# A change to a kernel

A Trainium2 kernel in Tile for eight cores. Each change is traced through the code before it is run; then its result is given, and at the end why.

## The inputs

From the reference program:

~~~python
kernel_name = 'mk_xattn_ffn_d1_seqx_r4_b8bc81'
~~~

The reference program's inputs, by name, type and shape, before any split over the cores:

~~~text
x: bfloat16 [8, 112, 1024]
ctx_4096: bfloat16 [8, 375, 1024]
L0_xattn_Wq: bfloat16 [1024, 4096]
L0_xattn_Wk: bfloat16 [1024, 512]
L0_xattn_Wv: bfloat16 [1024, 512]
L0_xattn_Wo: bfloat16 [4096, 1024]
L0_ffn_gate_w: bfloat16 [1024, 8]
L0_ffn_up_w: bfloat16 [1024, 2048]
L0_ffn_down_w: bfloat16 [2048, 1024]
L0_ffn_fc1_w: bfloat16 [1024, 512]
L0_ffn_fc2_w: bfloat16 [512, 1024]
L0_ffn_expert_w: bfloat16 [512, 512]
L0_ffn_ln_gamma: bfloat16 [1024]
L0_ffn_ln_beta: bfloat16 [1024]
~~~

## The kernel

This version passes the check below.

~~~python
import contextlib
import ml_dtypes
import numpy as np
import concourse.bass as bass
import concourse.tile as tile
from concourse import mybir
from concourse.libnrt import (
    PhysicalAddress,
    TRN2_NUM_CORES_PER_NODE,
    get_dma_mask_from_physical,
    logical_to_physical_core_id,
)
from concourse.kernels.custom_comms.operand import DstId, remote_transfer
BF = mybir.dt.bfloat16
F32 = mybir.dt.float32
ACTF = mybir.ActivationFunctionType
ALU = mybir.AluOpType
AX = mybir.AxisListType
D = 1024
NT = 112
NC_ = 375
KV = NT + NC_
KVP = 512
H2 = NT // 2
EPS = 1e-5
CN = (128, 128, 119, NT)
CS = (0, 128, 256, NC_)
def input_shard_spec():
    pair = ("core_a", "core_b")
    return {
        "x": (pair, None, None),
        "ctx_4096": (pair, None, None),
        "L0_xattn_Wq": (None, "hbm"),
        "L0_xattn_Wk": (None, "hbm"),
        "L0_xattn_Wv": (None, "hbm"),
        "L0_xattn_Wo": ("hbm", None),
    }
def _arm_info(arm):
    rank = arm.logical % 8
    first = arm.logical - rank
    phys = [
        logical_to_physical_core_id(
            (first + r) % TRN2_NUM_CORES_PER_NODE, arm.node_id_4, trn_type="TRN2"
        )
        for r in range(8)
    ]
    return rank, phys
def _engines(ps, pd, n=16):
    mask = get_dma_mask_from_physical(ps, pd)
    mine = [e for e in range(16) if mask >> e & 1][:n]
    return sum(1 << e for e in mine), len(mine)
def kernel(tc, ins, outs):
    nc = tc.nc
    x_in, ctx_in = ins["x"], ins["ctx_4096"]
    wq_in, wk_in, wv_in, wo_in = (ins["L0_xattn_" + n] for n in ("Wq", "Wk", "Wv", "Wo"))
    f = {n: ins["L0_ffn_" + n] for n in ("gate_w", "up_w", "down_w", "fc1_w", "fc2_w", "expert_w", "ln_gamma", "ln_beta")}
    out = outs[0]
    ET = mybir.EngineType
    ident_d = nc.inline_tensor(np.eye(128).astype(ml_dtypes.bfloat16), name="ident_table")
    nc.scalar.preload_act_table_set("natural_log_exp_and_others")
    with (
        tc.sbuf_pool(name="w", bufs=1) as wp,
        tc.sbuf_pool(name="work", bufs=2) as sp,
        tc.psum_pool(name="psc", bufs=2) as p_sc,
        tc.psum_pool(name="pav", bufs=2) as p_av,
        tc.psum_pool(name="psum", bufs=1) as p_sum,
        tc.psum_pool(name="pmm", bufs=3) as p_mm,
        tc.tile_pool(name="dram", bufs=1, space=bass.MemoryType.DRAM) as dp,
    ):
        def pers(name, shape, dt=BF, tag=None):
            return wp.tile(shape, dt, name=name, tag=tag or name)
        ident = pers("ident", [128, 128])
        ones = pers("ones", [128, 128])
        onesm = pers("onesm", [128, 128])
        xin = pers("xin", [NT, 2, D])
        craw = [[pers(f"craw0{c}", [128, D], tag=f"CR{c}")[0:CN[c]] for c in range(3)], []]
        wkv = pers("wkv", [128, 2, 8, 256], tag="WKV")
        wk, wv = wkv[:, 0], wkv[:, 1]
        wq = [pers("wq0", [128, 8, 1024], tag="W1"), pers("wq1", [128, 8, 1024], tag="W2")]
        wo = [pers("wo0", [128, 16, 512]), pers("wo1", [128, 16, 512])]
        up = [pers("up0", [128, 8, 1024]), pers("up1", [128, 8, 1024])]
        hTb = [pers("hT0", [128, 8, KVP], tag="HT0"), pers("hT1", [128, 8, NC_])]
        hT = [[h[:, :, CS[c]:CS[c] + CN[c]] for c in range(3)] for h in hTb]
        xT = pers("xT", [128, 8, 2, NT])
        q0 = pers("q0", [128, 2, 8, NT])
        q1 = pers("q1", [128, 2, 2, 8, H2])
        kT = [pers("kT_0", [128, 2, KV]), pers("kT_1", [128, 2, KV])]
        v = [pers("v_0", [128, 4, 256]), pers("v_1", [128, 4, 256])]
        a0 = pers("a0", [128, 16, NT])
        a1 = [pers("a1p", [128, 16, H2]), pers("a1o", [128, 16, H2])]
        part = [pers(f"part{t}", [128, 8, H2]) for t in range(2)]
        recv = [pers(f"recv{t}", [128, 8, H2]) for t in range(2)]
        own0 = pers("own0", [128, 8, H2], F32)
        rng = pers("rng", [1, 2, 8], F32)
        gamma = pers("gamma", [H2, D])
        beta = pers("beta", [H2, D])
        epst = pers("epst", [128, 1], F32)
        gate = pers("gate", [128, 8, 8])
        exw = pers("exw", [128, 4, 512])
        HALVES, WHOLE = [slice(0, 512), slice(512, D)], [slice(0, D)]
        groups = [(0, 0, H2, WHOLE), (1, 0, H2, HALVES)]
        gath = [[dp.tile([8, g[2], p.stop - p.start], BF, name=f"gath{i}{j}") for j, p in enumerate(g[3])]
                for i, g in enumerate(groups)]
        dma = nc.sync.dma_start
        wkr = wk_in.rearrange("(k p) n -> p k n", p=128)
        adma = nc.scalar.dma_start
        adma(out=craw[0][0], in_=ctx_in[0, 0:CN[0], :])
        adma(out=ident[:], in_=ident_d[:])
        adma(out=craw[0][1], in_=ctx_in[0, 128:128 + CN[1], :])
        adma(out=wk, in_=wkr)
        pid = nc.sync.partition_id()
        pid_a = nc.scalar.partition_id()
        own = (pid & 1) * H2
        oth = H2 - own
        dma(out=xin[0:H2], in_=x_in[:, bass.ds(oth, H2), :].rearrange("b s d -> s b d"))
        dma(out=xin[H2:NT], in_=x_in[:, bass.ds(own, H2), :].rearrange("b s d -> s b d"))
        dma(out=craw[0][2], in_=ctx_in[0, 256:256 + CN[2], :])
        dma(out=wv, in_=wv_in.rearrange("(k p) n -> p k n", p=128))
        wqv = wq_in.rearrange("(k p) n -> p k n", p=128)
        for i in range(4):
            dma(out=wq[0][:, :, i * 256:(i + 1) * 256], in_=wqv[:, :, i * 256:(i + 1) * 256])
        nc.gpsimd.memset(epst[:], EPS)
        nc.gpsimd.memset(ones[:], 1.0)
        nc.gpsimd.memset(onesm[:], 1.0 / D)
        mm = nc.tensor.matmul
        def rstd_of(mv, n):
            rstd = sp.tile([n, 1], F32, name="rstd", tag="rstd")
            nc.scalar.activation(rstd[:], mv[:, 1:2], ACTF.Ln, bias=epst[0:n], scale=1.0)
            nc.scalar.activation(rstd[:], rstd[:], ACTF.Exp, scale=-0.5)
            return rstd
        def aggr(st, n):
            mv = sp.tile([n, 2], F32, name="mv", tag="mv")
            nc.vector.bn_aggr(mv[:], st[:].rearrange("p a b -> p (a b)"))
            return mv
        xn, ln1 = [], {}
        def ln1_stats(b):
            st = sp.tile([NT, 2, 6], F32, name="st", tag="bnst")
            for i in range(2):
                nc.vector.bn_stats(st[:, i, :], xin[:, b, i * 512:(i + 1) * 512])
            ln1[b] = aggr(st, NT)
        def ln1_norm(b):
            mv = ln1[b]
            rstd = rstd_of(mv, NT)
            t = sp.tile([NT, D], BF, name=f"xn{b}", tag="xn", bufs=3)
            nc.vector.tensor_scalar(t[:], xin[:, b, :], mv[:, 0:1], rstd[:], op0=ALU.subtract, op1=ALU.mult)
            xn.append(t)
        evac_turn = [0]
        early = [True]
        def evac(dst, src):
            evac_turn[0] ^= 1
            if evac_turn[0] or early[0]:
                nc.scalar.copy(dst, src)
            else:
                nc.vector.tensor_copy(dst, src)
        def ctx_transpose(b, c):
            def go():
                ps = p_mm.tile([128, 8, 128], BF, name="tps", tag="mm")
                n = CN[c]
                for k in range(8):
                    nc.tensor.transpose(ps[:, k, 0:n], craw[b][c][:, k * 128:(k + 1) * 128], ident[0:n, 0:n])
                if (b, c) in ((0, 0), (0, 1)):
                    nc.vector.tensor_copy(hT[b][c], ps[:, :, 0:n])
                else:
                    evac(hT[b][c], ps[:, :, 0:n])
            return go
        def x_transpose(b):
            def go():
                ps = p_mm.tile([128, 8, 128], BF, name="tps", tag="mm")
                for k in range(8):
                    nc.tensor.transpose(ps[:, k, 0:NT], xn[b][:, k * 128:(k + 1) * 128], ident[0:NT, 0:NT])
                nc.vector.tensor_copy(xT[:, :, b, :], ps[:, :, 0:NT])
            return go
        def k_ctx(b, c):
            def go():
                ps = p_mm.tile([128, 2, 128], F32, name="kps", tag="mm")
                n = CN[c]
                for h in range(2):
                    for k in range(8):
                        mm(ps[:, h, 0:n], wk[:, k, h * 128:(h + 1) * 128], hT[b][c][:, k, :], start=(k == 0), stop=(k == 7))
                evac(kT[b][:, :, c * 128:c * 128 + n], ps[:, :, 0:n])
            return go
        def k_x(h):
            def go():
                ps = p_mm.tile([128, 2, NT], F32, name="kxps", tag="mm")
                for k in range(8):
                    mm(ps[:].rearrange("p b n -> p (b n)"), wk[:, k, h * 128:(h + 1) * 128],
                       xT[:, k].rearrange("p b n -> p (b n)"), start=(k == 0), stop=(k == 7))
                nc.vector.tensor_copy(kT[0][:, h, NC_:KV], ps[:, 0, :])
                nc.scalar.copy(kT[1][:, h, NC_:KV], ps[:, 1, :])
            return go
        def v_proj(b, c):
            def go():
                ps = p_mm.tile([128, 512], F32, name="vps", tag="mm")
                n = CN[c]
                for k in range(8):
                    lhs = hT[b][c][:, k, :] if c < 3 else xT[:, k, b, :]
                    mm(ps[0:n, 0:256], lhs, wv[:, k, :], start=(k == 0), stop=(k == 7))
                evac(v[b][0:n, c, :], ps[0:n, 0:256])
            return go
        SC = float(1.0 / np.sqrt(128.0))
        def q_proj(kv, g):
            def go():
                ps = p_mm.tile([128, 2, 2, NT], F32, name="qps", tag="mm")
                for i in range(2):
                    for k in range(8):
                        mm(ps[:, i].rearrange("p b n -> p (b n)"), wq[kv][:, k, (g + i) * 128:(g + i + 1) * 128],
                           xT[:, k].rearrange("p b n -> p (b n)"), start=(k == 0), stop=(k == 7))
                nc.vector.tensor_scalar(q0[:, kv, g:g + 2, :], ps[:, :, 0, :], SC, None, op0=ALU.mult)
                nc.scalar.mul(
                    q1[:, kv, :, g:g + 2, :].rearrange("p t g n -> p g t n"),
                    ps[:, :, 1, :].rearrange("p g (t n) -> p g t n", t=2), SC)
            return go
        def q_early(g):
            def go():
                ps = p_mm.tile([128, 2, 168], F32, name="qps", tag="mm")
                for i in range(2):
                    for k in range(8):
                        mm(ps[:, i], wq[1][:, k, (g + i) * 128:(g + i + 1) * 128],
                           xT[:, k].rearrange("p b n -> p (b n)")[:, 0:168], start=(k == 0), stop=(k == 7))
                nc.vector.tensor_scalar(q0[:, 1, g:g + 2, :], ps[:, :, 0:NT], SC, None, op0=ALU.mult)
                nc.scalar.mul(q1[:, 1, 0, g:g + 2, :], ps[:, :, NT:168], SC)
            return go
        def q_late(g):
            def go():
                ps = p_mm.tile([128, 4, H2], F32, name="qps", tag="mm")
                for i in range(4):
                    for k in range(8):
                        mm(ps[:, i], wq[1][:, k, (g + i) * 128:(g + i + 1) * 128], xT[:, k, 1, H2:NT],
                           start=(k == 0), stop=(k == 7))
                nc.scalar.mul(q1[:, 1, 1, g:g + 4, :], ps[:], SC)
            return go
        GW = 4 * NT
        agroups = []
        for kv in range(2):
            for h in (0, 4):
                agroups.append((0, kv, q0[:, kv, h:h + 4, :].rearrange("p g n -> p (g n)"),
                                a0[:, kv * 8 + h:kv * 8 + h + 4, :].rearrange("p g n -> p (g n)")))
        for t in range(2):
            for kv in range(2):
                agroups.append((1, kv, q1[:, kv, t].rearrange("p g n -> p (g n)"),
                                a1[t][:, kv * 8:(kv + 1) * 8, :].rearrange("p g n -> p (g n)")))
        att = [{} for _ in agroups]
        def stage_s(g, c):
            b, kv, q, _ = agroups[g]
            A = att[g]
            n = CN[c]
            if c == 0:
                A["pT"] = sp.tile([128, 4, GW], BF, name="pT", tag="pT")
                A["acc"] = sp.tile([128, 512], BF, name="acc", tag="acc")
            ps = p_sc.tile([128, GW], F32, name="sps", tag="sc")
            mm(ps[0:n], kT[b][:, kv, CS[c]:CS[c] + n], q, start=True, stop=True)
            nc.scalar.activation(A["pT"][0:n, c, :], ps[0:n], ACTF.Exp)
            if c:
                acc = A["acc"][0:n, 0:GW]
                nc.vector.tensor_tensor(acc, A["pT"][0:n, 0, :] if c == 1 else acc, A["pT"][0:n, c, :], op=ALU.add)
        def stage_sum(g):
            A = att[g]
            ps = p_sum.tile([128, GW], F32, name="sumps", tag="sum")
            mm(ps[:], ones[:], A["acc"][:, 0:GW], start=True, stop=True)
            A["r"] = sp.tile([128, GW], F32, name="rsum", tag="rsum")
            nc.scalar.activation(A["r"][:], ps[:], ACTF.Ln)
            nc.scalar.activation(A["r"][:], A["r"][:], ACTF.Exp, scale=-1.0)
            nc.vector.tensor_reduce(rng[:, 0, g:g + 1], ps[0:1], axis=AX.X, op=ALU.max)
            nc.vector.tensor_reduce(rng[:, 1, g:g + 1], ps[0:1], axis=AX.X, op=ALU.min)
        def stage_v(g, c):
            b, kv, _, dst = agroups[g]
            A = att[g]
            n = CN[c]
            if c == 0:
                A["av"] = p_av.tile([128, GW], F32, name="avps", tag="av")
            mm(A["av"][:], v[b][0:n, c, kv * 128:(kv + 1) * 128], A["pT"][0:n, c, :], start=(c == 0), stop=(c == 3))
            if c == 3:
                nc.vector.tensor_tensor(dst, A["av"][:], A["r"][:], op=ALU.mult)
        BIG = 1e20
        def flag_of(b):
            sl = slice(4 * b, 4 * b + 4)
            ok = sp.tile([1, 4], F32, name="ok", tag="ok")
            bad = sp.tile([1, 1], mybir.dt.int32, name="bad", tag="bad")
            nc.vector.tensor_scalar(ok[:], rng[:, 0, sl], BIG, None, op0=ALU.is_le)
            nc.vector.scalar_tensor_tensor(ok[:], rng[:, 1, sl], 1.0 / BIG, ok[:], op0=ALU.is_ge, op1=ALU.mult)
            nc.vector.tensor_reduce(ok[:, 0:1], ok[:], axis=AX.X, op=ALU.min)
            nc.vector.tensor_scalar(bad[:], ok[:, 0:1], 0.5, None, op0=ALU.is_lt)
            return bad
        def again_if(b, bad):
            rv = nc.values_load(bad[0:1, 0:1], engines=(ET.PE, ET.Activation, ET.DVE), min_val=0, max_val=1)
            with tc.If(rv > 0):
                fb = sp.tile([128, 4, GW], BF, name="fb", tag="pT")
                flat = fb[:].rearrange("p a b -> p (a b)")
                pr, pt, dg = flat[:, 0:512], flat[:, 512:1024].rearrange("p (a b) -> p a b", a=4), flat[:, 1024:1152]
                nc.vector.memset(pr[:, KV:KVP], 0.0)
                m = NT
                for _, kv, q, dst in agroups[4 * b:4 * b + 4]:
                    for j in range(4):
                        ps = p_mm.tile([128, 512], F32, name="fps", tag="mm")
                        mm(ps[0:m, 0:KV], q[:, j * m:(j + 1) * m], kT[b][:, kv, :], start=True, stop=True)
                        st = sp.tile([128, 3], F32, name="fst3", tag="fst3")
                        nc.vector.tensor_reduce(st[0:m, 0:1], ps[0:m, 0:KV], axis=AX.X, op=ALU.max, negate=True)
                        nc.scalar.activation(pr[0:m, 0:KV], ps[0:m, 0:KV], ACTF.Exp, bias=st[0:m, 0:1], scale=1.0,
                                             accum_out=st[0:m, 1:2])
                        nc.vector.reciprocal(st[0:m, 2:3], st[0:m, 1:2])
                        nc.vector.tensor_scalar(dg[0:m, 0:m], ident[0:m, 0:m], st[0:m, 2:3], None, op0=ALU.mult)
                        ps = p_mm.tile([128, 4, 128], F32, name="fpt", tag="mm")
                        for c in range(4):
                            mm(ps[:, c, 0:m], pr[0:m, CS[c]:CS[c] + 128], dg[0:m, 0:m], start=True, stop=True)
                        nc.scalar.copy(pt[:, :, 0:m], ps[:, :, 0:m])
                        ps = p_mm.tile([128, 128], F32, name="fav", tag="mm")
                        for c in range(4):
                            n = CN[c]
                            mm(ps[:, 0:m], v[b][0:n, c, kv * 128:(kv + 1) * 128], pt[0:n, c, 0:m], start=(c == 0), stop=(c == 3))
                        nc.vector.tensor_copy(dst[:, j * m:(j + 1) * m], ps[:, 0:m])
        wo_t = {}
        def wo_both(c):
            def go():
                if c % 4 == 0:
                    wo_t[0] = p_mm.tile([128, 4, NT], F32, name="wops", tag="mm")
                ps = wo_t[0]
                for h in range(16):
                    mm(ps[:, c % 4, :], wo[c // 4][:, h, (c % 4) * 128:(c % 4 + 1) * 128], a0[:, h, :],
                       start=(h == 0), stop=False, skip_group_check=True)
                mm(ps[:, c % 4, H2:NT], xin[:, 0, c * 128:(c + 1) * 128], ident[0:NT, H2:NT],
                   start=False, stop=True, skip_group_check=True)
                if c % 4 == 3:
                    nc.vector.tensor_copy(part[0][:, c - 3:c + 1, :], ps[:, :, 0:H2])
                    nc.scalar.copy(own0[:, c - 3:c + 1, :], ps[:, :, H2:NT])
            return go
        def wo_peer(c):
            def go():
                if c == 0:
                    wo_t[1] = p_mm.tile([128, 8, H2], F32, name="wop", tag="mm")
                ps = wo_t[1]
                for h in range(16):
                    mm(ps[:, c, :], wo[c // 4][:, h, (c % 4) * 128:(c % 4 + 1) * 128], a1[0][:, h, :],
                       start=(h == 0), stop=(h == 15))
                if c == 7:
                    evac(part[1][:], ps[:])
            return go
        ffn = {0: {}, 1: {}}
        down = [None, None]
        def wo_own(c):
            def go():
                if c == 0:
                    wo_t[2] = p_mm.tile([128, 8, H2], F32, name="woo", tag="mm")
                ps = wo_t[2]
                for h in range(16):
                    mm(ps[:, c, :], wo[c // 4][:, h, (c % 4) * 128:(c % 4 + 1) * 128], a1[1][:, h, :],
                       start=(h == 0), stop=False)
                mm(ps[:, c, :], xin[:, 1, c * 128:(c + 1) * 128], ident[0:NT, H2:NT], start=False, stop=True)
                if c == 7:
                    S = ffn[1]
                    S["x2"] = sp.tile([128, 8, H2], BF, name="x2", tag="x2")
                    S["sq"] = sp.tile([128, 8, H2], BF, name="sq", tag="sq")
                    nc.vector.tensor_tensor(S["x2"][:], ps[:], recv[1][:], op=ALU.add)
                    nc.vector.tensor_tensor(S["sq"][:], S["x2"][:], S["x2"][:], op=ALU.mult)
            return go
        def x2_first():
            S = ffn[0]
            S["x2"] = sp.tile([128, 8, H2], BF, name="x2", tag="x2")
            S["sq"] = sp.tile([128, 8, H2], BF, name="sq", tag="sq")
            nc.gpsimd.tensor_tensor(S["x2"][:], own0[:], recv[0][:], op=ALU.add)
            nc.gpsimd.tensor_tensor(S["sq"][:], S["x2"][:], S["x2"][:], op=ALU.mult)
        def ln2(t):
            S = ffn[t]
            def go():
                ps = p_mm.tile([128, 2, H2], F32, name="lnps", tag="mm")
                for i, s in enumerate((S["x2"], S["sq"])):
                    for k in range(8):
                        mm(ps[:, i, :], onesm[:], s[:, k, :], start=(k == 0), stop=(k == 7))
                mean = sp.tile([128, H2], F32, name="mean", tag="mean")
                var = sp.tile([128, H2], F32, name="var", tag="var")
                yc = sp.tile([128, 8, H2], F32, name="yc", tag="yc", bufs=1)
                nc.vector.tensor_copy(mean[:], ps[:, 0, :])
                nc.vector.tensor_tensor(var[:], mean[:], mean[:], op=ALU.mult)
                nc.vector.tensor_tensor(var[:], ps[:, 1, :], var[:], op=ALU.subtract)
                nc.vector.tensor_scalar(var[:], var[:], 0.0, None, op0=ALU.max)
                nc.scalar.activation(var[:], var[:], ACTF.Ln, bias=epst[:], scale=1.0)
                nc.scalar.activation(var[:], var[:], ACTF.Exp, scale=-0.5)
                nc.vector.tensor_tensor(yc[:], S["x2"][:], mean[:].unsqueeze(1).to_broadcast([128, 8, H2]), op=ALU.subtract)
                S["yT"] = sp.tile([128, 8, H2], BF, name="yT", tag="yT")
                nc.vector.tensor_tensor(S["yT"][:], yc[:], var[:].unsqueeze(1).to_broadcast([128, 8, H2]), op=ALU.mult)
            return go
        tail = [{} for _ in groups]
        def x2_rows(gi):
            t, lo, n, _ = groups[gi]
            G = tail[gi]
            def unit(i):
                def go():
                    if i == 0:
                        G["xb"] = sp.tile([n, D], BF, name="xb", tag="xn", bufs=3)
                    ps = p_sum.tile([n, 512], F32, name="x2ps", tag="sum")
                    for c in range(4):
                        mm(ps[:, c * 128:(c + 1) * 128], ffn[t]["x2"][:, i * 4 + c, lo:lo + n], ident[:], start=True, stop=True)
                    nc.vector.tensor_tensor(G["xb"][:, HALVES[i]], ps[:], beta[0:n, HALVES[i]], op=ALU.add)
                return go
            return [unit(i) for i in range(2)]
        def ffn_units(t):
            S = ffn[t]
            def gate_u():
                ps = p_mm.tile([H2, 8], F32, name="gps", tag="mm")
                for k in range(8):
                    mm(ps[:], S["yT"][:, k, :], gate[:, k, :], start=(k == 0), stop=(k == 7))
                top = sp.tile([H2, 8], F32, name="top", tag="top")
                nc.vector.max(top[:], ps[:])
                rw = sp.tile([H2, 1], F32, name="rw", tag="rw")
                nc.vector.tensor_tensor(rw[:], top[:, 0:1], top[:, 1:2], op=ALU.add)
                dg = sp.tile([H2, H2], BF, name="rwd", tag="rwd")
                nc.vector.tensor_scalar(dg[:], ident[0:H2, 0:H2], rw[:], None, op0=ALU.mult)
                S["dg"] = dg
            def fc1_u():
                ps = p_mm.tile([128, 4, H2], F32, name="f1ps", tag="mm")
                for m in range(4):
                    for k in range(8):
                        mm(ps[:, m, :], fc1[:, k, m * 128:(m + 1) * 128], S["yT"][:, k, :], start=(k == 0), stop=(k == 7))
                z = sp.tile([128, 4, H2], BF, name="z", tag="z")
                nc.scalar.copy(z[:], ps[:])
                S["z"] = z
            hid = S["hid"] = sp.tile([128, 16, H2], BF, name="hid", tag="hid")
            def up_u(j):
                def go():
                    ps = p_mm.tile([128, 4, H2], F32, name="ups", tag="mm")
                    for m in range(4):
                        for k in range(8):
                            lo = (j % 2) * 512 + m * 128
                            mm(ps[:, m, :], up[j // 2][:, k, lo:lo + 128], S["yT"][:, k, :],
                               start=(k == 0), stop=(k == 7))
                    r = sp.tile([128, 4, H2], BF, name="relu", tag="relu")
                    nc.scalar.activation(r[:], ps[:], ACTF.Relu)
                    nc.vector.tensor_tensor(hid[:, j * 4:(j + 1) * 4, :], r[:], r[:], op=ALU.mult)
                return go
            def bc_u():
                ps = p_mm.tile([128, H2], F32, name="bcps", tag="mm")
                mm(ps[:], ones[0:H2, :], S["dg"][:], start=True, stop=True)
                bc = sp.tile([128, H2], F32, name="bc", tag="bc")
                nc.vector.tensor_copy(bc[:], ps[:])
                S["bc"] = bc
            def ex_u():
                ps = p_mm.tile([128, 4, H2], F32, name="exps", tag="mm")
                for m in range(4):
                    for k in range(4):
                        mm(ps[:, m, :], exw[:, k, m * 128:(m + 1) * 128], S["z"][:, k, :], start=(k == 0), stop=(k == 3))
                e = sp.tile([128, 4, H2], BF, name="ex", tag="ex")
                nc.vector.tensor_tensor(e[:], ps[:], S["bc"][:].unsqueeze(1).to_broadcast([128, 4, H2]), op=ALU.mult)
                S["ex"] = e
            return dict(gate=gate_u, fc1=fc1_u, up=[up_u(j) for j in range(4)], bc=bc_u, ex=ex_u)
        def tail_units(gi):
            t, lo, n, _ = groups[gi]
            S, G = ffn[t], tail[gi]
            last = gi == len(groups) - 1
            pool, tag = (p_sc, "sc") if gi == 0 else (p_av, "av")
            def down_u(c):
                def go():
                    q = c // 2
                    if c % 2 == 0:
                        G["dps"] = p_mm.tile([128, 2, n], F32, name="dps", tag="mm")
                    ps = G["dps"]
                    for i in range(16):
                        mm(ps[:, c % 2, :], down[c // 4][:, i, (c % 4) * 128:(c % 4 + 1) * 128], S["hid"][:, i, lo:lo + n],
                           start=(i == 0), stop=False)
                    for i in range(4):
                        mm(ps[:, c % 2, :], fc2[:, i, c * 128:(c + 1) * 128], S["ex"][:, i, lo:lo + n], start=False, stop=(i == 3))
                    if c % 2:
                        sT = sp.tile([128, 2, n], BF, name="sT", tag="sT", bufs=4)
                        if not last or c < 7:
                            nc.scalar.copy(sT[:], ps[:])
                        else:
                            nc.vector.tensor_copy(sT[:], ps[:])
                        G["sT", q] = sT
                return go
            def back_u(q):
                def go():
                    i = q // 2
                    if q == 0:
                        G["st"] = sp.tile([n, 4, 6], F32, name="fst", tag="fst")
                    if q % 2 == 0:
                        G["fin", i] = pool.tile([n, 512], F32, name="finps", tag=tag)
                    ps = G["fin", i]
                    c0 = (q % 2) * 256
                    for c in range(2):
                        mm(ps[:, c0 + c * 128:c0 + (c + 1) * 128], G["sT", q][:, c, :], ident[:], start=True, stop=True)
                    nc.vector.bn_stats(G["st"][:, q, :], ps[:, c0:c0 + 256])
                return go
            def fin_u():
                mv = aggr(G["st"], n)
                rstd = rstd_of(mv, n)
                nmr = sp.tile([n, 1], F32, name="nmr", tag="nmr")
                u = pers(f"u{gi}", [128, D], tag=f"CR{gi}")[0:n]
                r = G["res"] = sp.tile([n, D], BF, name="res", tag="res")
                for i, h in enumerate(HALVES):
                    if last and i == 0:
                        nc.vector.scalar_tensor_tensor(u[:, h], G["fin", i][:], mv[:, 0:1], gamma[0:n, h], op0=ALU.subtract, op1=ALU.mult)
                        nc.vector.scalar_tensor_tensor(nmr[:], mv[:, 0:1], -1.0, rstd[:], op0=ALU.mult, op1=ALU.mult)
                        continue
                    if i == 0:
                        nc.vector.scalar_tensor_tensor(nmr[:], mv[:, 0:1], -1.0, rstd[:], op0=ALU.mult, op1=ALU.mult)
                    nc.scalar.activation(u[:, h], G["fin", i][:], ACTF.Identity, bias=nmr[:], scale=rstd[:])
                for i, h in enumerate(HALVES):
                    e = nc.vector if last or i else nc.gpsimd
                    if last and i == 0:
                        e.tensor_scalar(u[:, h], u[:, h], rstd[:], None, op0=ALU.mult)
                    else:
                        e.tensor_tensor(u[:, h], u[:, h], gamma[0:n, h], op=ALU.mult)
                    e.tensor_tensor(r[:, h], u[:, h], G["xb"][:, h], op=ALU.add)
            return [down_u(c) for c in range(8)], [back_u(q) for q in range(4)], fin_u
        GROUPS = [list(range(8))]
        POOL = [mybir.EngineType.Pool]
        NARMS = 4 * TRN2_NUM_CORES_PER_NODE
        coll = contextlib.ExitStack()
        cc = []
        def open_collective():
            cc.append(coll.enter_context(tc.collective(
                replica_groups=GROUPS, shared_outs=[r[:] for r in recv] + [g[:] for gt in gath for g in gt], sems=6)))
        def send_peer(t):
            tcc = cc[0]
            for arm in tc.SwitchCoreId(POOL, n=NARMS):
                rank, phys = _arm_info(arm)
                pd = phys[rank ^ 1]
                mask, n = _engines(phys[rank], pd)
                pa = PhysicalAddress.from_phys(pd)
                tcc.remote_dma_fused([remote_transfer(
                    dst_ids=[DstId(rid=arm.pa.rid, pnc=pa.pnc)], dma_engine_mask=mask,
                    remote_sem=tcc.sems[t].sem, src=part[t][:].rearrange("p a b -> p (a b)"),
                    dst=recv[t][:].rearrange("p a b -> p (a b)"))])
                tcc.wait_inc(tcc.sems[t], n, acquire=[recv[t][:]])
        def send_out(gi):
            tcc = cc[0]
            t, lo, n, pieces = groups[gi]
            res = tail[gi]["res"]
            for arm in tc.SwitchCoreId(POOL, n=NARMS):
                rank, phys = _arm_info(arm)
                for i, p in enumerate(pieces):
                    sem = tcc.sems[2 + gi + i]
                    if rank == 0:
                        total = sum(_engines(phys[r], phys[0])[1] for r in range(1, 8))
                        tcc.wait_inc(sem, total, acquire=[gath[gi][i][:]])
                    else:
                        mask, ne = _engines(phys[rank], phys[0])
                        pa = PhysicalAddress.from_phys(phys[0])
                        tcc.remote_dma_fused([remote_transfer(
                            dst_ids=[DstId(rid=arm.pa.rid, pnc=pa.pnc)], dma_engine_mask=mask,
                            remote_sem=sem.sem, src=res[:, p], dst=gath[gi][i][rank, :, :])])
            nc.sync.dma_start(out=out[t, lo:lo + n, :], in_=res[:])
            ov = out[:].rearrange("(k b) s d -> b k s d", b=2)
            for i, p in enumerate(pieces):
                gv = gath[gi][i][:].rearrange("(k h) s d -> h k s d", h=2)
                nc.sync.dma_start(out=ov[t, :, H2 + lo:H2 + lo + n, p], in_=gv[1], cond=(pid == 0))
                if gi == 0:
                    nc.sync.dma_start(out=ov[t, 1:4, lo:lo + n, p], in_=gv[0, 1:4], cond=(pid == 0))
                else:
                    nc.scalar.dma_start(out=ov[t, 1:4, lo:lo + n, p], in_=gv[0, 1:4], cond=(pid_a == 0))
        with tc.manual_schedule(engines={ET.PE, ET.Activation, ET.DVE}):
            warm = sp.tile([128, 512], BF, name="warm", tag="acc")
            nc.vector.memset(warm[:], 0.0)
            wps = p_mm.tile([128, 512], F32, name="wps", tag="mm")
            for _ in range(5):
                mm(wps[:], warm[:, 0:128], warm[:], start=True, stop=True)
            for c in range(2):
                ctx_transpose(0, c)()
            k_ctx(0, 0)()
            k_ctx(0, 1)()
            ln1_stats(0)
            ctx_transpose(0, 2)()
            ln1_norm(0)
            ln1_stats(1)
            v_proj(0, 0)()
            ln1_norm(1)
            k_ctx(0, 2)()
            v_proj(0, 1)()
            for c in range(3):
                craw[1].append(pers(f"craw1{c}", [128, D], tag=f"CR{c}")[0:CN[c]])
                dma(out=craw[1][c], in_=ctx_in[1, c * 128:c * 128 + CN[c], :])
            x_transpose(0)()
            v_proj(0, 2)()
            x_transpose(1)()
            for i in range(2):
                dma(out=wq[1][:, :, i * 512:(i + 1) * 512], in_=wqv[:, :, 1024 + i * 512:1024 + (i + 1) * 512])
            wov = wo_in.rearrange("(k p) n -> p k n", p=128)
            for i in range(2):
                dma(out=wo[i][:], in_=wov[:, :, i * 512:(i + 1) * 512])
            fc1 = pers("fc1", [128, 8, 512], tag="HT0")
            dma(out=fc1[:], in_=f["fc1_w"].rearrange("(k p) n -> p k n", p=128))
            dma(out=gate[:], in_=f["gate_w"].rearrange("(k p) n -> p k n", p=128))
            upv = f["up_w"].rearrange("(k p) n -> p k n", p=128)
            for i in range(2):
                dma(out=up[i][:], in_=upv[:, :, i * 1024:(i + 1) * 1024])
            dma(out=exw[:], in_=f["expert_w"].rearrange("(k p) n -> p k n", p=128))
            dma(out=gamma[:], in_=f["ln_gamma"][:].unsqueeze(0).to_broadcast([H2, D]))
            dma(out=beta[:], in_=f["ln_beta"][:].unsqueeze(0).to_broadcast([H2, D]))
            early[0] = False
            v_proj(0, 3)()
            for h in range(2):
                k_x(h)()
            for g in range(0, 4, 2):
                q_proj(0, g)()
        with tc.manual_schedule(engines={ET.PE}):
            f0 = ffn_units(0)
            f1 = ffn_units(1)
            def pipeline(g0, fills):
                for i in range(20):
                    g, c = g0 + i // 4, i % 4
                    fl = fills.get(i, [])
                    if i < 16:
                        stage_s(g, c)
                    for u in fl[:(len(fl) + 1) // 2]:
                        u()
                    if i >= 4:
                        if c == 1:
                            stage_sum(g - 1)
                        stage_v(g - 1, c)
                    for u in fl[(len(fl) + 1) // 2:]:
                        u()
            pipeline(0, {
                0: [q_proj(0, 4)], 2: [q_proj(0, 6)],
                4: [q_early(0)], 5: [ctx_transpose(1, 0)], 6: [q_early(2)], 7: [ctx_transpose(1, 1)],
                8: [q_early(4)], 9: [ctx_transpose(1, 2)], 10: [q_early(6)], 11: [k_ctx(1, 0)],
                13: [k_ctx(1, 1)], 15: [k_ctx(1, 2)], 17: [v_proj(1, 0)], 19: [v_proj(1, 1)]})
            downv = f["down_w"].rearrange("(k p) n -> p k n", p=128)
            def load_down(i):
                down[i] = pers(f"down{i}", [128, 16, 512], tag=f"W{i + 1}")
                dma(out=down[i][:], in_=downv[:, :, i * 512:(i + 1) * 512])
            load_down(0)
            open_collective()
            bad = flag_of(0)
            v_proj(1, 2)()
            v_proj(1, 3)()
            fc2 = pers("fc2", [128, 4, 1024], tag="WKV")
            dma(out=fc2[:], in_=f["fc2_w"].rearrange("(k p) n -> p k n", p=128))
            again_if(0, bad)
            def after_both():
                send_peer(0)
                x2_first()
            def q_done():
                load_down(1)
            pipeline(4, {
                0: [wo_both(0), wo_both(1)], 1: [wo_both(2), wo_both(3)], 2: [wo_both(4), wo_both(5)],
                3: [wo_both(6), wo_both(7), after_both], 5: [q_late(0)], 8: [q_late(4), q_done],
                17: [ln2(0)]})
            bad = flag_of(1)
            f0["fc1"]()
            f0["gate"]()
            f0["up"][0]()
            f0["bc"]()
            f0["up"][1]()
            again_if(1, bad)
            for c in range(8):
                wo_peer(c)()
            send_peer(1)
            f0["ex"]()
            f0["up"][2]()
            f0["up"][3]()
            for c in range(8):
                wo_own(c)()
            dn, bk, fin = tail_units(0)
            for c in range(2):
                dn[c]()
            ln2(1)()
            for c in range(2, 6):
                dn[c]()
            bk[0]()
            for u in x2_rows(0):
                u()
            f1["fc1"]()
            f1["gate"]()
            bk[1]()
            dn[6]()
            f1["up"][0]()
            f1["bc"]()
            f1["up"][1]()
            dn[7]()
            bk[2]()
            f1["up"][2]()
            bk[3]()
            fin()
            send_out(0)
            f1["ex"]()
            f1["up"][3]()
            for u in x2_rows(1):
                u()
            dn, bk, fin = tail_units(1)
            dn[0]()
            dn[1]()
            for q in range(1, 4):
                dn[2 * q]()
                bk[q - 1]()
                dn[2 * q + 1]()
            bk[3]()
            fin()
            send_out(1)
            coll.close()
~~~

## The check

Each version is built for the chip and then run in the instruction-level simulator with its race detector on. The run must end, and the outputs must be finite and agree with the reference within bounds. A version can fail by a data race, a semaphore race, a deadlock, NaN or inf, wrong values, a read of memory that it has not written, or a refusal by the build. The simulator fills memory that was never written with NaN and refuses most reads of bytes that still belong to an earlier tile. Tile gives a tile its slot at its first write; tiles of one tag take their slots in the order in which the code first writes them, while other ready work may be reordered; a deadlock over slots is found when the kernel is built. The race detector takes semaphore waits and drains, with what follows from them, as order. Queue order serves between TensorE's matmuls and transposes, except in the row-tile case below; on another engine it does not order a compute instruction's write after an earlier compute instruction's read, whatever the distance. It also counts as data races, when nothing orders them, two engines on one PSUM bank and 32-partition quadrant, reads included; two matmuls from different row tiles of one tiling mode into one bank and quadrant; and two Pool instructions in which different Q7 cores both read or both write the same 16 partitions, the cores being counted from each operand's start partition. A wait on an engine's compute instruction covers its earlier compute instructions. Most reads of SBUF or PSUM bytes last written under another tensor's name are refused, padding included.

## Change 1, to the kernel above

~~~diff
--- before.py
+++ after.py
@@ -283,7 +283,7 @@
             return bad
         def again_if(b, bad):
             rv = nc.values_load(bad[0:1, 0:1], engines=(ET.PE, ET.Activation, ET.DVE), min_val=0, max_val=1)
-            with tc.If(rv > 0):
+            with tc.If(rv > 0, preferred_fallthrough_block=False):
                 fb = sp.tile([128, 4, GW], BF, name="fb", tag="pT")
                 flat = fb[:].rearrange("p a b -> p (a b)")
                 pr, pt, dg = flat[:, 0:512], flat[:, 512:1024].rearrange("p (a b) -> p a b", a=4), flat[:, 1024:1152]
@@ -356,8 +356,8 @@
             S = ffn[0]
             S["x2"] = sp.tile([128, 8, H2], BF, name="x2", tag="x2")
             S["sq"] = sp.tile([128, 8, H2], BF, name="sq", tag="sq")
-            nc.gpsimd.tensor_tensor(S["x2"][:], own0[:], recv[0][:], op=ALU.add)
-            nc.gpsimd.tensor_tensor(S["sq"][:], S["x2"][:], S["x2"][:], op=ALU.mult)
+            nc.vector.tensor_tensor(S["x2"][:], own0[:], recv[0][:], op=ALU.add)
+            nc.vector.tensor_tensor(S["sq"][:], S["x2"][:], S["x2"][:], op=ALU.mult)
         def ln2(t):
             S = ffn[t]
             def go():
@@ -384,9 +384,9 @@
             G = tail[gi]
             def unit(i):
                 def go():
-                    if i == 0:
+                    if "xb" not in G:
                         G["xb"] = sp.tile([n, D], BF, name="xb", tag="xn", bufs=3)
-                    ps = p_sum.tile([n, 512], F32, name="x2ps", tag="sum")
+                    ps = (p_mm if i else p_sum).tile([n, 512], F32, name="x2ps", tag="mm" if i else "sum")
                     for c in range(4):
                         mm(ps[:, c * 128:(c + 1) * 128], ffn[t]["x2"][:, i * 4 + c, lo:lo + n], ident[:], start=True, stop=True)
                     nc.vector.tensor_tensor(G["xb"][:, HALVES[i]], ps[:], beta[0:n, HALVES[i]], op=ALU.add)
@@ -593,8 +593,8 @@
         with tc.manual_schedule(engines={ET.PE}):
             f0 = ffn_units(0)
             f1 = ffn_units(1)
-            def pipeline(g0, fills):
-                for i in range(20):
+            def pipeline(g0, fills, lo=0, hi=20):
+                for i in range(lo, hi):
                     g, c = g0 + i // 4, i % 4
                     fl = fills.get(i, [])
                     if i < 16:
@@ -619,61 +619,54 @@
             load_down(0)
             open_collective()
             bad = flag_of(0)
-            v_proj(1, 2)()
-            v_proj(1, 3)()
+            b1 = {
+                0: [v_proj(1, 2)], 1: [v_proj(1, 3)],
+                2: [wo_both(0), wo_both(1)], 3: [wo_both(2), wo_both(3)], 4: [wo_both(4), wo_both(5)],
+                5: [wo_both(6), wo_both(7), lambda: send_peer(0)], 7: [q_late(0)],
+                9: [x2_first, q_late(4), lambda: load_down(1)], 10: [ln2(0)],
+                14: [f0["fc1"]], 15: [f0["gate"]], 16: [f0["up"][0]], 17: [f0["up"][1], f0["bc"]],
+                18: [f0["ex"]], 19: [f0["up"][2]]}
+            pipeline(4, b1, 0, 2)
             fc2 = pers("fc2", [128, 4, 1024], tag="WKV")
             dma(out=fc2[:], in_=f["fc2_w"].rearrange("(k p) n -> p k n", p=128))
             again_if(0, bad)
-            def after_both():
-                send_peer(0)
-                x2_first()
-            def q_done():
-                load_down(1)
-            pipeline(4, {
-                0: [wo_both(0), wo_both(1)], 1: [wo_both(2), wo_both(3)], 2: [wo_both(4), wo_both(5)],
-                3: [wo_both(6), wo_both(7), after_both], 5: [q_late(0)], 8: [q_late(4), q_done],
-                17: [ln2(0)]})
+            pipeline(4, b1, 2, 20)
             bad = flag_of(1)
-            f0["fc1"]()
-            f0["gate"]()
-            f0["up"][0]()
-            f0["bc"]()
-            f0["up"][1]()
+            f0["up"][3]()
+            dn, bk, fin = tail_units(0)
+            for c in range(3):
+                dn[c]()
             again_if(1, bad)
+        with tc.manual_schedule(engines={ET.PE, ET.Activation, ET.DVE}):
             for c in range(8):
                 wo_peer(c)()
             send_peer(1)
-            f0["ex"]()
-            f0["up"][2]()
-            f0["up"][3]()
             for c in range(8):
                 wo_own(c)()
-            dn, bk, fin = tail_units(0)
-            for c in range(2):
-                dn[c]()
+            dn[3]()
+            bk[0]()
+            dn[4]()
             ln2(1)()
-            for c in range(2, 6):
-                dn[c]()
-            bk[0]()
-            for u in x2_rows(0):
-                u()
+            dn[5]()
+            bk[1]()
+            dn[6]()
+            x2_rows(0)[0]()
+            dn[7]()
+            bk[2]()
+            x2_rows(0)[1]()
             f1["fc1"]()
             f1["gate"]()
-            bk[1]()
-            dn[6]()
+            bk[3]()
             f1["up"][0]()
             f1["bc"]()
+            f1["ex"]()
             f1["up"][1]()
-            dn[7]()
-            bk[2]()
             f1["up"][2]()
-            bk[3]()
+            x2_rows(1)[0]()
+            f1["up"][3]()
+            x2_rows(1)[1]()
             fin()
             send_out(0)
-            f1["ex"]()
-            f1["up"][3]()
-            for u in x2_rows(1):
-                u()
             dn, bk, fin = tail_units(1)
             dn[0]()
             dn[1]()
~~~

### Trace

1. Hunks in order.
- `tc.If(rv > 0, preferred_fallthrough_block=False)`: a block-layout argument on the fallback branch.
- `x2_first`: two ops move from Pool to DVE; they touch `own0`, `recv[0]`, x2 and sq.
- `x2_rows`: `"xb" not in G` guard; unit 1 takes its bank from `p_mm` tag "mm" instead of `p_sum`.
- `pipeline` gains `lo`, `hi`.
- Second pipeline: dictionary `b1`, run 0..2, then fc2 and `again_if(0)`, then 2..20. Fills now hold v_proj, wo_both, send_peer(0), q_late, x2_first, ln2(0) and most f0 units.
- `up[3]` and `dn[0..2]` go before `again_if(1)`; the rest moves into a new `manual_schedule` over PE, Activation and DVE, in a new order.

2. The If argument. The guarded body and the condition are the same lines. Whether `tc.If` takes this keyword is in builder code that is left out, so nothing is claimed either way.

3. `x2_first` on DVE. Operands: `own0` [128,8,56] F32 in SBUF, `recv[0]` bf16 in SBUF, output bf16 in SBUF, all starting at partition 0. Two SBUF inputs in the same quadrant are what the Trainium skill's VectorE page asks for, so the quadrant hang does not arise. Who writes before? `own0` comes from `nc.scalar.copy(own0[:, c - 3:c + 1, :], ...)` at wo_both(3) and wo_both(7), trips 3 and 5. `recv[0]` is acquired by `tcc.wait_inc(tcc.sems[t], n, acquire=[recv[t][:]])` in send_peer(0), trip 5 second half. x2_first is trip 9. Tile sees all three accesses and makes the waits.

4. Could DVE waiting for the peer lock both cores? The peer's send needs `part[0]`, from wo_both(3) and wo_both(7), which need a0, before any read of `recv[0]`. Both cores send before they need to receive, so no cycle forms.

5. The split pipeline. Trip 0: g=4, c=0, stage_s(4,0), then v_proj(1,2). Trip 1: stage_s(4,1), then v_proj(1,3). Neither reaches `if i >= 4`. Then fc2 takes tag "WKV": the last readers of wk and wv are k_ctx(1,2) at trip 15 of the first pipeline and v_proj(1,3), both earlier in code. fc2's first reader is dn[0], much later.

6. Does the fallback for b=0 now cut into live tiles? Group 4's pT is first written at trip 0 and holds one "pT" slot of two. `fb` has tag "pT" and gets the other, since group 3's pT ended at stage_v(3,3). After the branch, trip 4 writes group 5's pT into the slot fb left; group 4's is released at trip 7. Group 4's `acc` stays live under another tag. No slot wait points backwards.

7. Must a0 be final before use? wo_both(0) starts at trip 2, after `again_if(0, bad)`, and reads `a0[:, h, :]`. The order holds in code and through the tracked writes of `dst`.

8. Operands of the moved attention fills. `agroups` 4..7 are (t0,kv0), (t0,kv1), (t1,kv0), (t1,kv1). Only group 7 reads `q1[:, 1, 1]`, at trip 12. q_late(0) is trip 7, q_late(4) trip 9: in time. At trip 9 the list has 3 entries, so x2_first and q_late(4) come first and load_down(1) after stage_v; wq[1], tag "W2", has no reader after that.

9. f0 units. ln2(0) at trip 10 writes yT; its S dictionary is filled by x2_first at trip 9. fc1 (14) sets z; gate (15) sets dg; trip 17 runs up[1], then bc, which reads dg; ex (18) reads z and bc. up[2] is trip 19, up[3] after the loop. Then dn[0] reads all 16 hid blocks and ex: all have been written.

10. "mm" slots (3) in this stretch. wo_both opens one bank over trips 2–3 and another over 4–5, and no other "mm" tile lies between except none at all; every later unit closes its tile with one evacuation. Nothing starves.

11. dn[2] opens dps1 and leaves it half filled over `again_if(1)`. In the branch fps, fpt and fav pass one after another through the two remaining slots; each is read out before the next but one is written. Is column 0 of dps1 harmed by dn[3]'s start? The Trainium skill's PSUM page says first_mm clears bits, not data, and column 0's group is complete with its fc2 matmuls, so its sum stays.

12. After the branch: wop and woo join dps1, exactly three. They need the two slots that fps, fpt and fav passed through, each read out in the branch. dn[3] completes dps1 and ACT copies it to sT1. dn[4] opens dps2 in a slot freed by dps1 or by wop's evac, both earlier in ACT or DVE order.

13. Fixed orders in the new block. DVE: x2 and sq of wo_own (wait `recv[1]`), bn_stats of bk[0], then mean, var, max, yc, yT. ACT: copy of dn[3], Ln, Exp, copy of dn[5]. PE: wo_own, dn[3], bk[0], dn[4], lnps, dn[5]. bk[0] reads sT0, made before the branch. Ln waits on DVE's max; yc and yT wait at most on ACT's Exp; ACT's preceding entry waits only on PE's dn[3]. Acyclic. send_peer(1) on Pool needs `part[1]`, evacuated at wo_peer(7), before DVE's wait.

14. Middle: bk[1] reads sT1; dn[6] opens dps3; x2_rows(0)[0] uses the "sum" bank, last held by sumps of group 7. dn[7] copies sT3 on ACT. bk[2] reads sT2, from dn[5]; fin halves 0 and 1 take both "sc" slots, freed by fin() later; no further "sc" tile comes. x2_rows(0)[1] builds new closures, but `G` is shared and holds xb, so the guard keeps the one tile. Its p_mm tile [56,512] F32 is one bank. bk[3] reads sT3.

15. f1: fc1, gate, up0, bc, ex, up1, up2. ex needs z and bc, both set. Each PSUM tile's reader comes right after it in ACT or DVE order; Relu on ACT feeds the DVE square of the same unit. Two "relu" slots suffice. x2_rows(1)[0] writes xb of group 1, fourth "xn" tile, in xn0's slot, read last by x_transpose(0); x2_rows(1)[1] takes "mm".

16. fin() of group 0 comes after all of that: needs st from bk[0..3] and xb; Pool does half 0, tracked. Tag "CR0" was last read by ctx_transpose(1,0). Group 1's tail uses "av" and the four "sT" slots, all released by bk[3].

17. Does the collective, opened in one manual block and closed in the next, matter? `coll` is an ExitStack, and closes after send_out(1). The final ACT DMA sits last in ACT's order behind Pool's wait, which needs only remote sends. Semaphore indices 2, 3, 4 are unchanged.

18. Weighing: no cycle, unwritten read or lost order was found. Unseen is whether the builder accepts the If keyword and a collective spanning manual blocks. The riskiest new access is dps1 held across the branch and completed by dn[3]; `start=False, stop=(i == 3)` closing column 0's group before, plus three slots against dps1, wop and woo, closes it. The forecast is a pass.

Verdict before the run: it passes the check (chance of passing: 80 in 100).

### Result

The version deadlocked.

~~~text
concourse.bass_interp.DeadlockException: Deadlock detected!
Tile fps_2813 (needed by I-2810, BassTileConditionalBlock from kernel.py::286) is waiting for a slot of tag 'mm' of pool 'pmm' (bufs=3); only 1 of that tag's slots is held (by dps_2777), but this control-flow block can't start until as many are free as its body uses.
If the tiles on a line above must be live at the same time, raise bufs= for their tag or give some of them another tag.
Core 0, ins I-3121, InstMatmult from kernel.py::332 deadlocked waiting for instruction I-2831, InstTensorCopy from kernel.py::310 to complete in instruction I-3121
Core 0, ins I-3121, InstMatmult from kernel.py::332 deadlocked waiting for instruction I-3112, InstMatmult from kernel.py::309 to start in instruction I-3121
Core 0, ins I-3122, InstMatmult from kernel.py::332 deadlocked waiting for instruction I-2831, InstTensorCopy from kernel.py::310 to complete in instruction I-3122
Core 0, ins I-3122, InstMatmult from kernel.py::332 deadlocked waiting for instruction I-3112, InstMatmult from kernel.py::309 to start in instruction I-3122
Core 0, ins I-3122, InstMatmult from kernel.py::332 deadlocked waiting for instruction I-3121, InstMatmult from kernel.py::332 to start in instruction I-3122
Core 0, ins I-3123, InstMatmult from kernel.py::332 deadlocked waiting for instruction I-3122, InstMatmult from kernel.py::332 to start in instruction I-3123
Core 0, ins I-3124, InstMatmult from kernel.py::332 deadlocked waiting for instruction I-3123, InstMatmu
~~~

## Trying a fix

The message, cut at its end, says the conditional block I-2810 cannot start: its body uses more `mm` slots than are free, and `dps_2777` holds one of three. Before `again_if(1, bad)` the change calls `dn[0]`, `dn[1]`, `dn[2]`. `down_u` opens `dps` at even `c` and reads it out only at odd `c`, so `dn[2]` leaves a bank held, and its releasing copy is traced in `dn[3]`, after the branch. The body writes fps, fpt and fav sixteen times each, so it asks for all three slots at entry, although they would rotate through two. Block and `dn[3]` wait for each other; the matmuls of kernel.py::332 queue behind. No `mm` tile may stay open there. Moving `dn[3]` ahead keeps the early down work; `again_if(0, bad)` holds no open `mm` tile.

~~~diff
--- before.py
+++ after.py
@@ -635,5 +635,5 @@
             f0["up"][3]()
             dn, bk, fin = tail_units(0)
-            for c in range(3):
+            for c in range(4):
                 dn[c]()
             again_if(1, bad)
@@ -644,5 +644,4 @@
             for c in range(8):
                 wo_own(c)()
-            dn[3]()
             bk[0]()
             dn[4]()
~~~

Both early `dps` tiles are now complete and copied to `sT` before the branch, so all three `mm` slots can be free at its entry. `dn[3]` needs only `down[0]`, `fc2`, `hid` and `ex`, all ready, and two of four `sT` slots are used. Afterwards wop, woo and dps2 fill the slots and lnps takes wop's. The remaining risk is a fault later in the new block that the deadlock hid, which weighs moderately. Chance of passing: 85 in 100.

The patched version passed the check.

The pass confirms that completing `dps` before `again_if(1, bad)` cures the deadlock, and that it hid no further fault the check can see; the patched version was not run on a chip. No synchronisation is added. The patch gives up `dn[3]` as PE work between `wo_own` and `bk[0]`. Writing `dn[2]` after the branch as well would also leave no "mm" tile open there; no run tried that.

## Why change 1 failed

The deciding rule stands in the message: the block "can't start until as many are free as its body uses". The language schedules a Tile `If` as one discrete unit, so the slots are counted at its start; the new `manual_schedule` keeps `dn[3]` behind wo_peer on PE, and wo_peer reads `a1[0]`, which the block writes. In the first passing kernel every "mm" tile opened before an `again_if` also has its last use written before it, and `dn` starts after both branches.

On a chip. The build stops while the instructions are being ordered, so no program exists and nothing reaches a chip.

The trace in hindsight. Step 11 reached the exact place and closed it wrongly: "fps, fpt and fav pass one after another through the two remaining slots". It assumed that a conditional block takes slots tile by tile like straight code. The printed code gave what was needed: `bufs=3`, three "mm" names in the body, and an evacuation under `if c % 2:` only. Step 12's count of dps1, wop and woo starts from a point that is never reached, and step 18 offers the held dps1 as safe.

Step 17 also errs with "behind Pool's wait": `tcc.wait_inc` only declares a coming count and holds no engine. The ACT DMA that reads `gath` waits for that count itself. Step 10 errs with "every later unit closes its tile with one evacuation": `ln2` reads its `lnps` tile twice on DVE, in the copy to `mean` and in the subtraction that writes `var`. Neither bears on the failure.

To carry over. When work is moved ahead of a Tile `If`, list every tile still open at the branch and, per tag, compare the free slots with all the slots the body uses, counted at its start. Where too few are free, an open tile closes a cycle if its last use follows the branch and a fixed order keeps that use behind work that needs what the block writes, as `dn[3]` stands behind wo_peer here.
